# A change to a kernel

A Trainium2 kernel in Tile. Each change is traced through the code before it is run; then its result is given, and at the end why.

## The inputs

From the reference program:

~~~python
kernel_name = 'mk_hybrid_d1_jaxref_r4_5baa11'
~~~

The reference program's inputs, by name, type and shape:

~~~text
L0_attn_a_x: float32 [1, 4096, 256]
L0_attn_a_Wi: float32 [256, 256]
L0_attn_a_bi: float32 [256]
L0_attn_a_Wf: float32 [256, 256]
L0_attn_a_bf: float32 [256]
L0_attn_a_Wo: float32 [256, 256]
L0_attn_a_bo: float32 [256]
L0_attn_a_Ws: float32 [256, 256]
L0_attn_a_bs: float32 [256]
L0_attn_a_gamma: float32 [256]
L0_attn_a_beta: float32 [256]
L0_attn_b_Wq: float32 [256, 256]
L0_attn_b_bq: float32 [256]
L0_attn_b_Wk: float32 [256, 256]
L0_attn_b_bk: float32 [256]
L0_attn_b_Wv: float32 [256, 256]
L0_attn_b_bv: float32 [256]
L0_attn_b_Wo: float32 [256, 256]
L0_attn_b_bo: float32 [256]
L0_ffn_W_r: float32 [256, 256]
L0_ffn_W_k: float32 [256, 256]
L0_ffn_W_v: float32 [256, 256]
L0_ffn_mu_r: float32 [256]
L0_ffn_mu_k: float32 [256]
~~~

## The kernel

This version passes the check below.

~~~python
from contextlib import ExitStack
import numpy as np
import concourse.bass as bass
import concourse.tile as tile
from concourse import mybir
from concourse.masks import make_identity
from concourse._compat import with_exitstack
F32 = mybir.dt.float32
F32R = mybir.dt.float32r
BF16 = mybir.dt.bfloat16
AF = mybir.ActivationFunctionType
ALU = mybir.AluOpType
AX = mybir.AxisListType
PSUM = bass.MemoryType.PSUM
DRAM = bass.MemoryType.DRAM
P = 128
T = 4096
D = 256
NB = 8
QB = 512
HB = 256
HD = 16
NG = 4
EPS = 1e-5
NEG = -3e38
RINGS = 6, 6
SETS = 2, 3
LEAD = 160
RATE = 1.25
FIRST = [0], [1, 2], [3, 4, 5, 6]
LAG = 8
VW = 16 * (HD + 1) + 15
@with_exitstack
def hybrid_kernel(ctx: ExitStack, tc: tile.TileContext, x, w_s4, w_ffn, w_att, cvec, rvec, out):
    nc = tc.nc
    consts = ctx.enter_context(tc.tile_pool(name="consts", bufs=1))
    dram = ctx.enter_context(tc.tile_pool(name="dram", bufs=1, space=DRAM))
    small = ctx.enter_context(tc.tile_pool(name="small", bufs=2))
    att = ctx.enter_context(tc.tile_pool(name="att", bufs=1))
    psum = ctx.enter_context(tc.tile_pool(name="psum", bufs=1, space=PSUM))
    BI, BF, BO, BS, MUR, MUK, BQ, BK = range(8)
    GAM, BET, BV, BOA = range(4)
    WI, WF, WO, WS = range(4)
    WR, WK, WV = range(3)
    AQ, AK, AV, AO = range(4)
    nh = QB // HB * NB
    nj = HB // P
    kd = [dram.tile([8, 2, 48, QB], F32, name=f"kd{b}") for b in range(NB)]
    qd = [dram.tile([8, 2, 48, QB], F32, name=f"qd{b}") for b in range(NB)]
    vd = [dram.tile([P, 4, VW], F32, name=f"vd{b}") for b in range(NB)]
    x2d = [dram.tile([P, nj, D], F32, name=f"x2d{h}") for h in range(nh)]
    od = [dram.tile([P, 4, D], F32, name=f"od{b}") for b in range(NB)]
    turns = {"st": FIRST[0], "mx": FIRST[1], "o": [7], "dense": [5, 6, 0, 3, 1, 4, 2]}
    taken = dict.fromkeys(turns, 0)
    def bank(who, shape, name):
        i = turns[who][taken[who] % len(turns[who])]
        taken[who] += 1
        return psum.tile(shape, F32, tag=f"b{i}", name=name)
    def set_turns(who, banks):
        turns[who], taken[who] = banks, 0
    ident = consts.tile([P, P], F32, name="ident")
    make_identity(nc, ident)
    cv = consts.tile([P, 8, 2], F32, name="cv")
    nc.scalar.dma_start(cv, cvec)
    rv = consts.tile([P, 4, D], F32, name="rv")
    hb = consts.tile([P, 3, 2], F32, name="hb")
    nc.vector.tensor_scalar(hb, cv[:, 0:3, :], 0.5, None, ALU.mult)
    omu = consts.tile([P, 2, 2], F32, name="omu")
    nc.vector.tensor_scalar(omu, cv[:, MUR:MUK + 1, :], -1.0, 1.0, ALU.mult, ALU.add)
    mhalf = consts.tile([P, 4], F32, name="mhalf")
    nc.gpsimd.memset(mhalf, -0.5)
    carry = [consts.tile([P, 2, 1], F32, name=f"carry{i}") for i in range(2)]
    for t in carry:
        nc.gpsimd.memset(t, 0.0)
    ident_bf = consts.tile([P, P], BF16, name="ident_bf")
    nc.vector.tensor_copy(ident_bf, ident)
    mask_bf = consts.tile([P, P], BF16, name="mask_bf")
    nc.gpsimd.memset(mask_bf, 0.0)
    nc.gpsimd.affine_select(mask_bf, mask_bf, [[-1, P]], ALU.is_ge, NEG, base=0, channel_multiplier=1)
    class Dense:
        def __init__(self, work, bufs):
            self.work, self.bufs = work, bufs
        def tile(self, shape, tag, name, dtype=F32):
            return self.work.tile(shape, dtype, tag=tag, bufs=self.bufs.get(tag, 1), name=name)
        def parts(self, tag, n):
            return self.tile([P, 2, 2, HB], tag, f"{tag}_{n}", F32R)
        def split_weights(self, pool, src, name, eng):
            hi = pool.tile([P, 2, D], F32R, name=f"{name}_hi")
            lo = pool.tile([P, 2, D], F32R, name=f"{name}_lo")
            raw = self.tile([P, 2, D], "u", f"{name}_raw")
            eng.dma_start(raw, src)
            nc.scalar.copy(hi, raw)
            nc.gpsimd.tensor_tensor(lo, raw, hi.bitcast(F32), ALU.subtract)
            return hi, lo
        def normalise(self, dst, src, n):
            mv = small.tile([P, nj, 2], F32, tag=f"mv{n[0]}", name=f"mv_{n}")
            for j in range(nj):
                st = small.tile([P, 6], F32, tag=f"st{n[0]}", name=f"st_{n}_{j}")
                nc.vector.bn_stats(st, src[:, j])
                nc.vector.bn_aggr(mv[:, j], st)
            rs = small.tile([P, nj], F32, tag=f"rs{n[0]}", name=f"rs_{n}")
            nc.gpsimd.tensor_scalar(rs, mv[:, :, 1], EPS, None, ALU.add)
            nc.gpsimd.tensor_tensor(rs, rs, mhalf[:, 0:nj], ALU.pow)
            nm = small.tile([P, nj], F32, tag=f"nm{n[0]}", name=f"nm_{n}")
            nc.vector.scalar_tensor_tensor(nm, mv[:, :, 0], -1.0, rs, ALU.mult, ALU.mult)
            for j in range(nj):
                nc.scalar.activation(dst[:, j], src[:, j], AF.Identity, bias=nm[:, j:j + 1], scale=rs[:, j:j + 1])
        def turn(self, src, n):
            ps = bank("dense", [P, 2, HB], f"tp_{n}")
            for c in range(2):
                for j in range(nj):
                    nc.tensor.transpose(ps[:, c, j * P:(j + 1) * P], src[:, j, c * P:(c + 1) * P], ident)
            return ps
        def split(self, t, src, eng):
            nc.scalar.copy(t[:, 0], src)
            eng.tensor_tensor(t[:, 1], src, t[:, 0].bitcast(F32), ALU.subtract)
        def turn_split(self, src, tag, n):
            t = self.parts(tag, n)
            self.split(t, self.turn(src, n), nc.vector)
            return t
        def project(self, w, t, n):
            ps = bank("dense", [P, 2, HB], f"pj_{n}")
            terms = [(a, b, c) for c in range(2) for a, b in ((0, 0), (1, 0), (0, 1))]
            for e in range(2):
                for i, (a, b, c) in enumerate(terms):
                    nc.tensor.matmul(ps[:, e], w[a][:, c, e * P:(e + 1) * P], t[:, b, c], start=(i == 0), stop=(i == 5))
            return ps
        def project_tok(self, t, w, n):
            ps = bank("dense", [P, nj, D], f"pt_{n}")
            terms = [(a, b, c) for c in range(2) for a, b in ((0, 0), (1, 0), (0, 1))]
            for j in range(nj):
                for k, (a, b, c) in enumerate(terms):
                    nc.tensor.matmul(ps[:, j], t[:, b, c, j * P:(j + 1) * P], w[a][:, c], start=(k == 0), stop=(k == 5))
            return ps
        def ffn(self, dst, src, which, w, n):
            u = self.tile([P, nj, D], "u", f"fu_{n}")
            self.normalise(u, src, f"f{n}")
            ut = self.tile([P, 2, HB + 1], "fut", f"fut_{n}")
            nc.gpsimd.tensor_copy(ut[:, :, 0:1], carry[which])
            nc.scalar.copy(ut[:, :, 1:HB + 1], self.turn(u, f"f{n}"))
            yield
            nc.gpsimd.tensor_copy(carry[which], ut[:, :, HB:HB + 1])
            mixed = {}
            for m in (1, 0):
                mx = self.tile([P, 2, HB], "mx", f"mx{m}_{n}")
                for c in range(2):
                    nc.scalar.activation(mx[:, c], ut[:, c, 0:HB], AF.Copy, scale=omu[:, m, c:c + 1])
                    nc.vector.scalar_tensor_tensor(mx[:, c], ut[:, c, 1:HB + 1], cv[:, MUR + m, c:c + 1], mx[:, c],
                                                   ALU.mult, ALU.add)
                mixed[m] = self.parts(f"mix{m}", n)
                self.split(mixed[m], mx, nc.gpsimd)
            ps = self.project(w[WK], mixed[1], f"k{n}")
            k = self.tile([P, 2, HB], "k", f"k_{n}")
            nc.scalar.activation(k, ps, AF.Relu)
            nc.vector.tensor_tensor(k, k, k, ALU.mult)
            ka = self.parts("ka", n)
            self.split(ka, k, nc.vector)
            yield
            ps = self.project_tok(mixed[0], w[WR], f"r{n}")
            r = self.tile([P, nj, D], "r", f"r_{n}")
            nc.scalar.activation(r, ps, AF.Tanh, scale=0.5)
            yield
            ps = self.project_tok(ka, w[WV], f"v{n}")
            nc.vector.scalar_tensor_tensor(r, r, 1.0, ps, ALU.add, ALU.mult)
            nc.vector.scalar_tensor_tensor(dst, r, 0.5, src, ALU.mult, ALU.add)
            yield
    def alternate(streams):
        streams = list(streams)
        while streams:
            for s in list(streams):
                try:
                    next(s)
                    yield
                except StopIteration:
                    streams.remove(s)
    ring, sets = [], []
    def add_tiles(pool, nring, nsets):
        for _ in range(nsets):
            i = add_tiles.sets
            add_tiles.sets += 1
            qs = [pool.tile([P, QB], F32R, name=f"q{i}{h}") for h in range(4)]
            for t in qs:
                nc.gpsimd.memset(t.bitcast(F32), 0.0)
            sets.append(qs)
        for _ in range(nring):
            i = add_tiles.ring
            add_tiles.ring += 1
            kt = pool.tile([P, 2, QB], F32R, name=f"kr{i}")
            nc.gpsimd.memset(kt.bitcast(F32), 0.0)
            nc.gpsimd.memset(kt[0:2].bitcast(F32), 1.0)
            nc.gpsimd.memset(kt[64:66].bitcast(F32), 1.0)
            ring.append((kt, pool.tile([P, 4, 83], F32, name=f"vr{i}")))
    add_tiles.sets = add_tiles.ring = 0
    mst = [att.tile([P, 4, 32], F32, name=f"mst{i}") for i in range(2)]
    units = [(g, b) for g in range(NG) for b in range(NB)]
    kv, qset = {}, {}
    pieces = {"n": 0}
    ready = {}
    state = {"lead": 0, "loaded": 0, "max": -1, "main": -1, "credit": 0.0, "fill": 0.0, "ahead": False}
    last_pe = [None]
    later = []
    def in_turn(ins):
        if last_pe[0] is not None:
            tc.add_manual_dep(ins.ins, last_pe[0].ins.name, mybir.DependencyInfo(
                mybir.DependencyClass.NoSync, mybir.DependencyReason.DATA), reason="in_turn")
        last_pe[0] = ins
    def load_ahead():
        while state["loaded"] < len(units):
            g, b = units[state["loaded"]]
            if b not in ready or not ring or not sets:
                return
            kt, v = kv[g, b] = ring.pop(0)
            for half in range(2):
                nc.sync.dma_start(kt[64 * half + 2:64 * half + 50].bitcast(F32),
                                  kd[b][2 * g:2 * g + 2, half].rearrange("a r t -> r a t"))
            qs = qset[g, b] = sets.pop(0)
            for h in range(4):
                r0 = 64 * (h % 2)
                nc.gpsimd.memset(qs[h][r0:r0 + 2].bitcast(F32), 0.0)
                nc.sync.dma_start(qs[h][r0 + 2:r0 + 50].bitcast(F32), qd[b][2 * g + h // 2, h % 2])
            nc.sync.dma_start(v, vd[b][:, :, 68 * g:68 * g + 83])
            state["loaded"] += 1
    def unit_max(g, b):
        n = f"{g}{b}"
        qs = qset[g, b]
        mp = small.tile([P, 16, 8], F32, tag="mp", name=f"mp{n}")
        for h in range(4):
            for j in range(4):
                q = qs[h][:, j * P:(j + 1) * P]
                for c in range(b + 1):
                    ps = bank("mx", [P, QB], f"mx{n}_{h}_{j}_{c}")
                    keys = kv[g, c][0][:, h // 2]
                    w = QB
                    if c < b:
                        in_turn(nc.tensor.matmul(ps, q, keys, start=True, stop=True))
                    else:
                        w = (j + 1) * P
                        w2 = max(w, 256)
                        in_turn(nc.tensor.matmul(ps[:, 0:w2], q, keys[:, 0:w2], start=True, stop=False))
                        in_turn(nc.tensor.matmul(ps[:, w - P:w], ident_bf, mask_bf, start=False, stop=True))
                    nc.vector.tensor_reduce(mp[:, 4 * j + h, c:c + 1], ps[:, 0:w], AX.X, ALU.max)
                    yield
        m = small.tile([P, 4, 4], F32, tag="m", name=f"m{n}")
        nc.vector.tensor_reduce(m.rearrange("p a b -> p (a b)"), mp[:, :, 0:b + 1], AX.X, ALU.max)
        ms = mst[units.index((g, b)) % 2]
        hi = small.tile([P, 4, 4], F32R, tag="mhi", name=f"mhi{n}")
        nc.vector.tensor_scalar(hi, m, -1.0, None, ALU.mult)
        nc.vector.tensor_copy(ms[:, :, 0:8:2], hi.bitcast(F32))
        nc.vector.scalar_tensor_tensor(ms[:, :, 1:8:2], m, -1.0, hi.bitcast(F32), ALU.mult, ALU.subtract)
        def finish():
            pt = bank("mx", [P, QB], f"mt{n}")
            for j in range(4):
                in_turn(nc.tensor.transpose(pt[0:32, j * P:(j + 1) * P], ms[:, j], ident))
            mr = small.tile([8, QB], F32R, tag="mr", bufs=1, name=f"mr{n}")
            nc.scalar.copy(mr, pt[0:8])
            for h in range(4):
                r0 = 64 * (h % 2)
                nc.sync.dma_start(qs[h][r0:r0 + 2].bitcast(F32), mr[2 * h:2 * h + 2].bitcast(F32))
        later.append([6, (g, b), finish])
    def all_max():
        for i, (g, b) in enumerate(units):
            while state["loaded"] <= i or (not state["ahead"] and pieces["n"] < ready[b] + LAG):
                yield False
            for _ in unit_max(g, b):
                yield True
            state["max"] = i
    stream = all_max()
    def search(n):
        for _ in range(n):
            more = next(stream, False)
            state["lead"] += more
            if not more:
                return False
        return True
    def pass_time(upto=None):
        for item in list(later):
            item[0] -= 1
            if item[0] <= 0 or item[1] == upto:
                later.remove(item)
                item[2]()
    fillers = []
    front_pools, back_pools = ExitStack(), ExitStack()
    late = {}
    def widen():
        if not late:
            front_pools.close()
            late["more"] = back_pools.enter_context(tc.tile_pool(name="more", bufs=1, reuse_waits="tile"))
            late["back"] = back_pools.enter_context(tc.tile_pool(name="back", bufs=1, reuse_waits="tile"))
            add_tiles(late["more"], RINGS[1], SETS[1])
            state["ahead"] = True
            set_turns("mx", [3, 4, 5, 6])
            set_turns("st", [0, 1, 2])
            load_ahead()
    def fill(n):
        for _ in range(n):
            while fillers:
                try:
                    if next(fillers[0]) is not False:
                        pieces["n"] += 1
                    break
                except StopIteration:
                    fillers.pop(0)
            if not fillers:
                widen()
                return
            load_ahead()
    def unit_main(i, search_rate, fill_rate):
        g, b = units[i]
        n = f"{g}{b}"
        qs = qset[g, b]
        o = bank("o", [P, QB], f"o{n}")
        nk = 4 * b + 4
        pend = None
        def values(i, kb, kj, q0, p):
            for h in range(4):
                in_turn(nc.tensor.matmul(o[32 * h:32 * h + 32, q0:], kv[g, kb][1][:, kj, 17 * h:17 * h + 32],
                                         p[:, h, q0:], start=(i == 0), stop=(i == nk - 1), tile_position=(0, 32 * h)))
        order = list(range(4 * b, nk)) + list(range(4 * b))
        for i, kt in enumerate(order):
            kb, kj = divmod(kt, 4)
            q0 = kj * P if kb == b else 0
            s0 = min(q0, 256)
            p = att.tile([P, 4, QB], F32, tag="p", bufs=3, name=f"p{n}_{kt}")
            for h in range(4):
                st = bank("st", [P, QB], f"s{n}_{kt}_{h}")
                in_turn(nc.tensor.matmul(st[:, s0:], kv[g, kb][0][:, h // 2, kj * P:(kj + 1) * P], qs[h][:, s0:],
                                         start=True, stop=True))
                state["lead"] -= 1
                state["credit"] += search_rate(4 * i + h)
                k = int(state["credit"])
                state["credit"] -= k
                search(k)
                state["fill"] += fill_rate(4 * i + h)
                k = int(state["fill"])
                state["fill"] -= k
                fill(k)
                pass_time()
                nc.scalar.activation(p[:, h, q0:], st[:, q0:], AF.Exp, scale=0.25)
            if kb == b:
                nc.gpsimd.affine_select(p[:, :, q0:q0 + P], p[:, :, q0:q0 + P], [[0, 4], [1, P]], ALU.is_ge, 0.0,
                                        base=0, channel_multiplier=-1)
            if pend is not None:
                values(*pend)
            pend = (i, kb, kj, q0, p)
        values(*pend)
        ot = att.tile([P, QB], F32, tag="ot", name=f"ot{n}")
        nc.scalar.copy(ot, o)
        def finish():
            pt = bank("mx", [P, 4, P], f"ott{n}")
            for j in range(4):
                in_turn(nc.tensor.transpose(pt[:, j], ot[:, j * P:(j + 1) * P], ident))
            ptv = pt.rearrange("p j (h w) -> p j h w", w=32)
            rc = small.tile([P, 4, 4], F32, tag="rc", name=f"rc{n}")
            nc.vector.reciprocal(rc, ptv[:, :, :, 16])
            oa = att.tile([P, 4, 64], F32, tag="oa", bufs=2, name=f"oa{n}")
            nc.vector.tensor_tensor(oa.rearrange("p j (h w) -> p j h w", w=16), ptv[:, :, :, 0:16],
                                    rc.unsqueeze(3).to_broadcast([P, 4, 4, 16]), ALU.mult)
            nc.sync.dma_start(od[b][:, :, 64 * g:64 * g + 64], oa)
            done.add((g, b))
        later.append([6, ("o", g, b), finish])
        sets.append(qset.pop((g, b)))
        if b == NB - 1:
            ring.extend(kv.pop((g, c)) for c in range(NB))
        load_ahead()
    done = set()
    fr = front_pools.enter_context(tc.tile_pool(name="front", bufs=1, reuse_waits="tile"))
    de = Dense(fr, {"x": 4, "hl": 2, "u": 2, "su": 3, "ut": 2, "y": 2, "x1": 2, "x2": 2, "fut": 2})
    ws4, wffn, watt = {}, {}, {}
    xs = {}
    def load_x(h):
        if h < nh:
            xs[h] = de.tile([P, nj, D], "x", f"x_{h}")
            nc.sync.dma_start(xs[h], x[h * HB:(h + 1) * HB].rearrange("(j p) d -> p j d", p=P))
    load_x(0)
    for i, nm, eng in ((WS, "ws", nc.sync), (WI, "wi", nc.scalar), (WF, "wf", nc.sync), (WO, "wo", nc.scalar)):
        ws4[i] = de.split_weights(fr, w_s4[:, i], nm, eng)
    nc.scalar.dma_start(rv, rvec.partition_broadcast(P))
    for h in (1, 2):
        load_x(h)
    for i, nm in ((WK, "wk"), (WR, "wr"), (WV, "wv")):
        wffn[i] = de.split_weights(consts, w_ffn[:, i], nm, nc.sync)
    for i, nm in ((AQ, "aq"), (AK, "ak"), (AV, "av")):
        watt[i] = de.split_weights(fr, w_att[:, i], nm, nc.sync)
    vstage = fr.tile([P, nj, VW], F32, name="vstage")
    nc.gpsimd.memset(vstage, 1.0)
    hlast = [None]
    x1s, x2s = {}, {}
    us, uts, ys = {}, {}, {}
    def enter(h):
        u = us[h] = de.tile([P, nj, D], "su", f"u_{h}")
        de.normalise(u, xs[h], f"a{h}")
        nc.gpsimd.tensor_tensor(xs[h], xs[h], rv[:, BET:BET + 1].to_broadcast([P, nj, D]), ALU.add)
        uts[h] = de.turn_split(u, "ut", f"a{h}")
        load_x(h + 3)
        yield
    def recur(h):
        ut = uts.pop(h)
        g = {}
        for i in (WS, WI, WF, WO):
            ps = de.project(ws4[i], ut, f"g{h}_{i}")
            g[i] = de.tile([P, 2, HB], "y" if i == WO else f"g{i}", f"g{i}_{h}")
            for e in range(2):
                if i == WS:
                    nc.scalar.activation(g[i][:, e], ps[:, e], AF.Tanh, bias=cv[:, BS, e:e + 1])
                else:
                    nc.scalar.activation(g[i][:, e], ps[:, e], AF.Tanh, bias=hb[:, i, e:e + 1], scale=0.5)
            if i == WI:
                nc.vector.scalar_tensor_tensor(g[WS], g[WI], 1.0, g[WS], ALU.add, ALU.mult)
            if i == WF:
                nc.gpsimd.tensor_scalar(g[WF], g[WF], 0.5, 0.5, ALU.mult, ALU.add)
                hs = de.tile([P, 2, HB], "h", f"h{h}")
                for e in range(2):
                    nc.vector.tensor_tensor_scan(hs[:, e], g[WF][:, e], g[WS][:, e],
                                                 0.0 if h == 0 else hlast[0][:, e], ALU.mult, ALU.add)
                hlast[0] = small.tile([P, 2, 1], F32, tag="hl", name=f"hl{h}")
                nc.gpsimd.tensor_copy(hlast[0], hs[:, :, HB - 1:HB])
            if i == WO:
                ys[h] = g[WO]
                nc.vector.scalar_tensor_tensor(ys[h], g[WO], 1.0, hs, ALU.add, ALU.mult)
            yield
    def leave(h):
        xt, u, y = xs.pop(h), us.pop(h), ys.pop(h)
        ps = bank("dense", [P, nj, D], f"zp_{h}")
        for j in range(nj):
            for c in range(2):
                nc.tensor.transpose(ps[:, j, c * P:(c + 1) * P], y[:, c, j * P:(j + 1) * P], ident)
        nc.vector.scalar_tensor_tensor(u, ps, 0.25, u, ALU.mult, ALU.add)
        de.normalise(u, u, f"z{h}")
        nc.gpsimd.tensor_tensor(u, u, rv[:, GAM:GAM + 1].to_broadcast([P, nj, D]), ALU.mult)
        x1s[h] = de.tile([P, nj, D], "x1", f"x1_{h}")
        nc.gpsimd.tensor_tensor(x1s[h], u, xt, ALU.add)
        yield
    def first_ffn(h):
        x2s[h] = de.tile([P, nj, D], "x2", f"x2_{h}")
        yield from de.ffn(x2s[h], x1s.pop(h), 0, wffn, f"1{h}")
        nc.sync.dma_start(x2d[h], x2s[h])
    def qkv(h):
        b, t0 = h // 2, HB * (h % 2)
        u = de.tile([P, nj, D], "u", f"u3_{h}")
        de.normalise(u, x2s.pop(h), f"c{h}")
        ut = de.turn_split(u, "u3t", f"c{h}")
        yield
        for w, bias, dst, isk in ((AK, BK, kd[b], True), (AQ, BQ, qd[b], False)):
            ps = de.project(watt[w], ut, f"qk{h}_{w}")
            for e in range(2):
                hl = de.tile([P, 2, HB], "hl", f"hl{h}_{e}_{w}", F32R)
                hi, lo = hl[:, 0], hl[:, 1]
                nc.scalar.activation(hi, ps[:, e], AF.Identity, bias=cv[:, bias, e:e + 1])
                nc.vector.scalar_tensor_tensor(lo, ps[:, e], cv[:, bias, e:e + 1], hi.bitcast(F32), ALU.add, ALU.subtract)
                for k, t in enumerate((hi, lo, hi) if isk else (hi, hi, lo)):
                    nc.sync.dma_start(
                        dst[4 * e:4 * e + 4, :, 16 * k:16 * k + 16, t0:t0 + HB].rearrange("a h r t -> (a h) r t"),
                        t.bitcast(F32))
            yield
        ps = de.project_tok(ut, watt[AV], f"v{h}")
        nc.vector.tensor_tensor(
            vstage[:, :, 0:272].rearrange("p j (h w) -> p j h w", w=17)[:, :, :, 0:16],
            ps.rearrange("p j (h w) -> p j h w", w=16),
            rv[:, BV].rearrange("p (h w) -> p h w", w=16).unsqueeze(1).to_broadcast([P, nj, 16, 16]), ALU.add)
        nc.sync.dma_start(vd[b][:, nj * (h % 2):nj * (h % 2) + nj], vstage)
        if h % 2:
            ready[b] = pieces["n"]
        yield
    def front():
        stages = (enter, recur, leave, first_ffn, qkv)
        for k in range(nh + len(stages) - 1):
            yield from alternate(stage(k - i) for i, stage in reversed(list(enumerate(stages))) if 0 <= k - i < nh)
    fillers.append(front())
    fill(20)
    for t in mst:
        nc.gpsimd.memset(t, 0.0)
    add_tiles(att, RINGS[0], SETS[0])
    while 0 not in ready:
        fill(1)
    fill(LAG)
    set_turns("dense", FIRST[2])
    def back(bk):
        wo = bk.split_weights(late["back"], w_att[:, AO], "ao", nc.sync)
        x3s = {}
        def project_out(h):
            b, j0 = h // 2, nj * (h % 2)
            oa = bk.tile([P, nj, D], "oa", f"boa{h}")
            nc.sync.dma_start(oa, od[b][:, j0:j0 + nj])
            x3 = x3s[h] = bk.tile([P, nj, D], "x", f"x3{h}")
            nc.sync.dma_start(x3, x2d[h])
            oat = bk.turn_split(oa, "oat", f"o{h}")
            nc.gpsimd.tensor_tensor(x3, x3, rv[:, BOA:BOA + 1].to_broadcast([P, nj, D]), ALU.add)
            yield
            ps = bk.project_tok(oat, wo, f"ao{h}")
            nc.vector.tensor_tensor(x3, ps, x3, ALU.add)
            yield
        def second_ffn(h):
            x3 = x3s.pop(h)
            yield from bk.ffn(x3, x3, 1, wffn, f"2{h}")
            nc.sync.dma_start(out[h * HB:(h + 1) * HB].rearrange("(j p) d -> p j d", p=P), x3)
        for h in range(nh):
            streams = [second_ffn(h - 1)] if h else []
            if (NG - 1, h // 2) in done:
                streams.append(project_out(h))
                yield from alternate(streams)
            else:
                yield from alternate(streams)
                while (NG - 1, h // 2) not in done:
                    yield False
                yield from project_out(h)
        yield from second_ffn(nh - 1)
    for i, (g, b) in enumerate(units):
        while state["max"] < i:
            if not search(1):
                fill(1)
            pass_time()
        pass_time((g, b))
        ns = 16 * (b + 1)
        if fillers and g == 0:
            goal = min(28 * (b + 3) + 14 * 4, 14 * nh + 8) - pieces["n"]
            rate = max(goal, 0) / ns
            left = 16 * (b + 2) / ns
            unit_main(i, lambda k: left, lambda k: rate)
        elif g == NG - 1:
            if b == 0:
                bk = Dense(late["back"], {"x": 2})
                set_turns("mx", [3, 4, 5])
                set_turns("dense", [6])
                fillers.append(back(bk))
            rate = 12 * 1.2 / ns
            unit_main(i, lambda k: RATE if state["lead"] < LEAD else 1.0, lambda k: rate)
        else:
            unit_main(i, lambda k: RATE if state["lead"] < LEAD else 1.0, lambda k: 0.0)
        state["main"] = i
    for item in list(later):
        item[2]()
    set_turns("dense", [6, 0, 1, 2, 3, 4, 5])
    while fillers:
        fill(1)
    back_pools.close()
def kernel(**inputs):
    import concourse.bacc as bacc
    from concourse.bass_utils import run_bass_kernel_spmd
    a = {k: np.asarray(v) for k, v in inputs.items()}
    def mat(w):
        return w.reshape(2, P, D).transpose(1, 0, 2)
    arrays = {
        "x": a["L0_attn_a_x"].reshape(T, D),
        "w_s4": np.stack([mat(a["L0_attn_a_" + n]) for n in ("Wi", "Wf", "Wo", "Ws")], 1),
        "w_ffn": np.stack([mat(a["L0_ffn_" + n].T) for n in ("W_r", "W_k", "W_v")], 1),
        "w_att": np.stack([mat(a["L0_attn_b_" + n].T) for n in ("Wq", "Wk", "Wv", "Wo")], 1),
        "cvec": np.stack([a[n].reshape(2, P).T for n in (
            "L0_attn_a_bi", "L0_attn_a_bf", "L0_attn_a_bo", "L0_attn_a_bs", "L0_ffn_mu_r", "L0_ffn_mu_k",
            "L0_attn_b_bq", "L0_attn_b_bk")], 1),
        "rvec": np.stack([a[n] for n in ("L0_attn_a_gamma", "L0_attn_a_beta", "L0_attn_b_bv", "L0_attn_b_bo")], 0),
    }
    nc = bacc.Bacc("TRN2", target_bir_lowering=False, num_devices=1)
    feed, args = {}, []
    for n, v in arrays.items():
        v = np.ascontiguousarray(v)
        feed[f"in_{n}_dram"] = v
        args.append(nc.dram_tensor(f"in_{n}_dram", v.shape, mybir.dt.from_np(v.dtype), kind="ExternalInput").ap())
    args.append(nc.dram_tensor("out_0_dram", (T, D), F32, kind="ExternalOutput").ap())
    with tile.TileContext(nc) as tc:
        hybrid_kernel(tc, *args)
    r = run_bass_kernel_spmd(nc, [feed], core_ids=[0])
    return r.results[0]["out_0_dram"].reshape(1, T, D)
~~~

## The check

Each version is built for the chip and then run in the instruction-level simulator with its race detector on. The run must end, and the outputs must be finite and agree with the reference within bounds. A version can fail by a data race, a semaphore race, a deadlock, NaN or inf, wrong values, a read of memory that it has not written, or a refusal by the build. The simulator fills memory that was never written with NaN and refuses most reads of bytes that still belong to an earlier tile. Tile gives a tile its slot at its first write; tiles of one tag take their slots in the order in which the code first writes them, while other ready work may be reordered; a deadlock over slots is found when the kernel is built.

## Change 1, to the kernel above

~~~diff
--- before.py
+++ after.py
@@ -163,16 +163,17 @@
             ps = self.project_tok(ka, w[WV], f"v{n}")
             nc.vector.scalar_tensor_tensor(r, r, 1.0, ps, ALU.add, ALU.mult)
             nc.vector.scalar_tensor_tensor(dst, r, 0.5, src, ALU.mult, ALU.add)
-            yield
-    def alternate(streams):
-        streams = list(streams)
-        while streams:
-            for s in list(streams):
-                try:
-                    next(s)
+    def in_periods(order, n):
+        running = {}
+        for k in range(n + max(d for _, d in order)):
+            for stage, d in order:
+                h = k - d
+                if 0 <= h < n:
+                    if (stage, h) not in running:
+                        running[stage, h] = stage(h)
+                    while next(running[stage, h], None) is False:
+                        yield False
                     yield
-                except StopIteration:
-                    streams.remove(s)
     ring, sets = [], []
     def add_tiles(pool, nring, nsets):
         for _ in range(nsets):
@@ -461,11 +462,8 @@
         if h % 2:
             ready[b] = pieces["n"]
         yield
-    def front():
-        stages = (enter, recur, leave, first_ffn, qkv)
-        for k in range(nh + len(stages) - 1):
-            yield from alternate(stage(k - i) for i, stage in reversed(list(enumerate(stages))) if 0 <= k - i < nh)
-    fillers.append(front())
+    E, R, L, F, Q = enter, recur, leave, first_ffn, qkv
+    fillers.append(in_periods([(R, 1), (F, 3), (Q, 4), (R, 1), (F, 3), (Q, 4), (R, 1), (F, 2), (Q, 4), (R, 1), (E, 0), (Q, 4), (L, 1), (F, 2)], nh))
     fill(20)
     for t in mst:
         nc.gpsimd.memset(t, 0.0)
@@ -479,6 +477,8 @@
         x3s = {}
         def project_out(h):
             b, j0 = h // 2, nj * (h % 2)
+            while (NG - 1, b) not in done:
+                yield False
             oa = bk.tile([P, nj, D], "oa", f"boa{h}")
             nc.sync.dma_start(oa, od[b][:, j0:j0 + nj])
             x3 = x3s[h] = bk.tile([P, nj, D], "x", f"x3{h}")
@@ -493,17 +493,8 @@
             x3 = x3s.pop(h)
             yield from bk.ffn(x3, x3, 1, wffn, f"2{h}")
             nc.sync.dma_start(out[h * HB:(h + 1) * HB].rearrange("(j p) d -> p j d", p=P), x3)
-        for h in range(nh):
-            streams = [second_ffn(h - 1)] if h else []
-            if (NG - 1, h // 2) in done:
-                streams.append(project_out(h))
-                yield from alternate(streams)
-            else:
-                yield from alternate(streams)
-                while (NG - 1, h // 2) not in done:
-                    yield False
-                yield from project_out(h)
-        yield from second_ffn(nh - 1)
+        O, F = project_out, second_ffn
+        return in_periods([(F, 1), (O, 0), (F, 1), (O, 0), (F, 1), (F, 0)], nh)
     for i, (g, b) in enumerate(units):
         while state["max"] < i:
             if not search(1):
~~~

### Trace

1. Hunks in order.
 - `Dense.ffn` loses its last `yield`. `alternate` is replaced by `in_periods(order, n)`, which calls `next` once per listed `(stage, d)`, and again while it returns False, on item `h = k - d`.
 - `front()` is replaced by a 14-entry list over `enter, recur, leave, first_ffn, qkv`. This moves the relative order of writes to tags `x, su, ut, y, x1, x2, fut, mix*, ka, r, u` and the order in which the "dense" banks are taken.
 - `project_out` gains `while (NG - 1, b) not in done: yield False`.
 - The loop in `back` is replaced by `return in_periods([...], nh)`, with six entries. No shape, pool size, `bufs` or bank list changes.

2. Does each stage appear as often as it has pieces?
 - `enter` has one yield and E is listed once. `recur` yields once for each of WS, WI, WF, WO, and (R,1) is listed four times. `leave` yields once, and L is listed once.
 - `ffn` now has three yields plus the tail, and that tail holds the `scalar_tensor_tensor(dst...)` and then, in `first_ffn`, `nc.sync.dma_start(x2d[h], x2s[h])`. That is four `next` calls. F appears as (F,3),(F,3),(F,2),(F,2), which is four. The fourth call exhausts the generator, `next(..., None)` returns None, and None is not False, so the loop moves on.
 - `qkv` has 1 + 2 + 1 yields, and Q appears four times. Nothing stands after a final yield in `enter`, `recur`, `leave` or `qkv`, so no code is dropped.

3. Do the data reach each stage in time? Positions 1 to 14 in a period are R F3 Q R F3 Q R F2 Q R E Q L F2.
 - Item 0: k=0 runs E(0) and sets `uts[0]`, `us[0]`. k=1 runs R(0) at 1, 4, 7, 10, so `ys[0]` exists at 10, then L(0) at 13 pops it and sets `x1s[0]`. k=2 runs F(0) at 8 and 14, popping `x1s[0]` at 8. k=3 runs F(0) at 2 and 5, writing x2 and x2d. k=4 runs Q(0) at 3, 6, 9, 12, popping `x2s[0]`.
 - Middle, k=8: R(7), F(5) ends, F(6) begins, Q(4), E(8), L(7). F(5) ends at 5 and F(6) starts at 8.
 - Last: `range(n + max d)` is range(20). k=19 runs only Q(15), so nothing is cut off.

4. Is state carried across items still in order? `hlast` is written in R(h)'s third piece, and R(h+1) starts in the next period. `carry[0]` is read in F piece 1 and updated in piece 2 (k=h+2, position 14). F(h+1) piece 1 is at k=h+3, position 8, which is later. Both chains stay ordered.

5. Slots with one buffer. `mix0`, `mix1`, `ka`, `k`, `r`, `mx` live from F piece 2 (k=h+2, position 14) to piece 4 (k=h+3, position 5). F(h+1) first writes them at k=h+3, position 14. `h`, `gWS`, `gWI`, `gWF` stay inside R(h). `u3t` stays inside Q(h).

6. Slots with several buffers.
 - x1 (2): x1_h runs from k=h+1 position 13 to k=h+3 position 5, and x1_{h+2} is written at k=h+3 position 13.
 - x2 (2): first written at k=h+3 position 5, last read at k=h+4 position 3.
 - su (3) and ut (2): each spans one period boundary. y (2) is local to a period. fut (2) is local as well.

7. Can tag `x` (4) deadlock? E(h) calls `load_x(h + 3)`, whose slot is that of x_{h-1}. L(h-1) runs in the same period at 13, after E at 11. So the load's slot is freed by a read that comes later in code. L(h-1) needs u, y, a dense bank and x1_{h-1}, whose slot belonged to x1_{h-3}, finished at position 5. None depends on x_{h+3}, and other ready work may pass the waiting DMA. The old order had L(h-1) a whole period later than this load, so the wait has shortened. There is no cycle.

8. PSUM. Every "dense" tile is taken, filled by PE and evacuated within one piece (`turn`, `project`, `project_tok`, `leave`). No piece yields while holding one. With `set_turns("dense", [6])` in the back phase, one bank is therefore enough. Attention uses banks 0, 1–2 and 7 early on, and 0–2, 3–5 and 7 late. The `in_turn` chain contains only attention instructions.

9. Counters. Pieces total 14 × 16 = 224, as before (1+4+1+4+4 per item). Through k=4 the sum is 1+6+8+10+14 = 39, and Q(1)'s last piece at k=5 is about number 51, so `ready[0]` comes after `fill(20)` and after `add_tiles(att...)`. `ready[7]` is 223, and the front filler never reaches 231, but the exhausted filler leads `fill` to `widen()`, which sets `ahead`. The seventh key tile needed by unit (0,6) also arrives from `widen`, since `fill(1)` keeps running. `late["back"]` thus exists before g=3.

10. Does `load_ahead` read unwritten DRAM? `ready[b]` is set in Q(2b+1) piece 4, after the kd, qd and vd DMAs of both halves are in the code. Tile then orders the read after them.

11. Back phase. `back` has become a plain function, so `split_weights` runs at the append, after `late["back"]` exists. It returns a generator, which suits `next(fillers[0])`.
 - `project_out` has two non-False yields, and O is listed twice. F is at (1),(1),(1),(0), four pieces. For item h: k=h runs O, O, then F piece 1 at position 6, where `x3s.pop(h)` finds the tile with its sum done. k=h+1 runs pieces 2, 3, 4 at 1, 3, 5.
 - Tag x (2): x3_h ends at k=h+1 position 5 and x3_{h+2} starts at k=h+2. fut (1) is read at k=h+1 position 1 and rewritten at position 6. mix0, ka and r finish at 3, 5 and 5. oat (1) stays within O. The last period, k=16, finishes F(15) and its `out` DMA.

12. Can the False wait hang the trace? `fill` breaks after one False. `done` is filled by `finish`, and the tail runs `for item in list(later): item[2]()` before `while fillers`. The wait sits before the `od[b]` DMA, so the read follows all writes in code. O(h) may hold up F(h-1) piece 3, which leaves only back tiles waiting. No attention tile needs them.

13. Names. `alternate` has no remaining user. `E, R, L, F, Q` do not collide with `P, T, D`, and `F` inside `back` is local. SBUF use does not change, because tags and `bufs` are the same.

14. Weighing. The riskiest access is the x_{h+3} load waiting on the later-coded L(h-1), closed by `x1s[h] = de.tile(..., "x1", ...)` with its slot already free and by nothing in `leave` touching x_{h+3}. Piece counts match everywhere. The forecast is a pass.

Verdict before the run: it passes the check (chance of passing: 92 in 100).

### Result

The version passed the check.

## Why change 1 passed

A near version produced NaN or inf:

~~~text
NonfiniteError: x2d0_93 has 65536 nan elements, 100%
~~~

From that version to this one:

~~~diff
--- before.py
+++ after.py
@@ -164,5 +164,4 @@
             nc.vector.scalar_tensor_tensor(r, r, 1.0, ps, ALU.add, ALU.mult)
             nc.vector.scalar_tensor_tensor(dst, r, 0.5, src, ALU.mult, ALU.add)
-            yield
     def in_periods(order, n):
         running = {}
@@ -465,6 +464,5 @@
         yield
     E, R, L, F, Q = enter, recur, leave, first_ffn, qkv
-    fillers.append(in_periods([(R, 1), (F, 3), (Q, 4), (R, 1), (F, 3), (Q, 4), (R, 1), (E, 0), (Q, 4), (R, 1),
-                               (F, 2), (Q, 4), (L, 1), (F, 2)], nh))
+    fillers.append(in_periods([(R, 1), (F, 3), (Q, 4), (R, 1), (F, 3), (Q, 4), (R, 1), (F, 2), (Q, 4), (R, 1), (E, 0), (Q, 4), (L, 1), (F, 2)], nh))
     fill(20)
     for t in mst:
~~~

`in_periods` advances each generator once per list entry, apart from repeated calls while it returns False, and never drains it. The place most easily broken is therefore the code after a stage's last yield. `first_ffn` stores its result there: `nc.sync.dma_start(x2d[h], x2s[h])`. F is listed four times.

With three yields in `ffn`, the fourth `next` computes `dst`, returns to `first_ffn`, issues the store and ends. `next(..., None)` then gives None, which is not False.

The near version kept a `yield` after `nc.vector.scalar_tensor_tensor(dst, r, 0.5, src, ALU.mult, ALU.add)`. Its fourth call stopped there, and a fifth entry did not exist, so no x2d store was ever traced. `project_out` still reads with `nc.sync.dma_start(x3, x2d[h])`. The message fits: x2d0 holds 128 × 2 × 256 = 65536 elements, 100% NaN, which is memory never written.

By the same count, the trailing store in `second_ffn` is lost too: the diff does not touch its list of four F entries. The message does not name that store.

The near version also places (E, 0) earlier and (F, 2) later. Both lists hold four F entries, so that move cannot restore or drop the store. The deciding rule comes from the code: a stage needs at least as many list entries as the `next` calls, those that return False not counted, that it takes to run its last line.

On a chip. No chip run of this version is shown, and a pass in the simulator leaves that open.

The trace in hindsight. The forecast was right. Step 2 decided it: three yields plus the tail make four `next` calls against four F entries, and it names the x2d store as part of that tail. Step 11 makes the same count for `second_ffn`, and its last period k=16 issues the `out` DMA. Recounted, the numbers hold: 14 × 16 = 224, 1+6+8+10+14 = 39, and `ready[7]` = 223. The result settles the doubt of step 7 about the x slot and that of step 12 about the False wait. Step 14 named the x_{h+3} load as the riskiest access, while the near run failed at the tail store of step 2.

To carry over. When a driver that drains generators is replaced by a fixed list of `next` calls, count the yields of each stage, nested `yield from` included, and check that one call remains for any code after the last yield, such as a store to DRAM.
